# A change to a kernel

A Trainium2 kernel in raw Bass. Each change is traced through the code before it is run; then its result is given, and at the end why.

## The inputs

From the reference program:

~~~python
kernel_name = 'mk_metaformer_d2_conv_nchw256_r4_e4d76e'
~~~

The reference program's inputs, by name, type and shape:

~~~text
x: float32 [8, 64, 24, 24]
L0_conv_w11: float32 [32, 64]
L0_conv_g1: float32 [32]
L0_conv_b1: float32 [32]
L0_conv_m1: float32 [32]
L0_conv_v1: float32 [32]
L0_conv_w12: float32 [64, 496]
L0_conv_g2: float32 [64]
L0_conv_b2: float32 [64]
L0_conv_m2: float32 [64]
L0_conv_v2: float32 [64]
L0_conv_wfc: float32 [64, 128]
L0_conv_bfc: float32 [64]
L0_ffn_Wr: float32 [64, 8]
L0_ffn_br: float32 [8]
L0_ffn_W1: float32 [8, 64, 128]
L0_ffn_b1: float32 [8, 128]
L0_ffn_W2: float32 [8, 128, 64]
L0_ffn_b2: float32 [8, 64]
L0_ffn_gamma: float32 [64]
L0_ffn_beta: float32 [64]
L1_conv_w: float32 [64, 64, 3, 3]
L1_ffn_Wg: float32 [64, 8]
L1_ffn_bg: float32 [8]
L1_ffn_W1: float32 [8, 64, 256]
L1_ffn_b1: float32 [8, 256]
L1_ffn_W2: float32 [8, 256, 64]
L1_ffn_b2: float32 [8, 64]
~~~

## The kernel

This version passes the check below. Parts that the changes do not touch are left out, as marked.

~~~python
from contextlib import ExitStack
import numpy as np
import concourse.bass as bass
from concourse import mybir
BATCH, CH, HT, WD = 8, 64, 24, 24
PIX = HT * WD
MID = 32
EXP = 8
F0 = 128
F1 = 256
HID = F1 // 128
PAIRS = BATCH // 2
COLS = PAIRS * PIX
BANK = 384
TILE = 128
NT = COLS // TILE
NCH = COLS // BANK
GROUPS = 2
GCH = NCH // GROUPS
GCOLS = COLS // GROUPS
GN = 2 * NT // GROUPS
PIECES = 4
PIECE = BANK // PIECES
STATS = 3
STAT = BANK // STATS
HALFPIX = PIX // 2
ROWS = HT // 2
GT = 4
GRAMS = 4
TAPS = 9
PADW = WD + 2
PADN = (HT + 2) * PADW
CAPACITY = -(-BATCH * PIX * 5 // (4 * EXP))
UNITS = EXP * HID
TEAM = 2
TEAMS = EXP // TEAM
BLOCKS = F1 // 64
# ... lines 38 to 40 left out
ALU = mybir.AluOpType
ACT = mybir.ActivationFunctionType
AX = mybir.AxisListType.X
EARLY = {
# ... lines 45 to 51 left out
LATE = {
    "conv": TAPS * CH, "wg": 32, "bg": EXP, "order": EXP, "b1": UNITS, "b2": EXP,
    "w1": EXP * F1, "w2": UNITS * CH,
}
def places(table):
    out, at = {}, 0
    for name, n in table.items():
        out[name] = (at, at + n)
        at += n
    return out, at
def chunk(c):
    return slice(c * BANK, (c + 1) * BANK)
def chunks_for(p):
    return -(-(p + 1) * PIX // BANK)
def chunks_under(q):
    return -(-(SPANS[q][0] + SPANS[q][1]) // BANK)
def images_for(c):
    return -(-(c + 1) * BANK // PIX)
def images_in(c):
    return c * BANK // PIX
def pieces(c):
    out, a = [], c * BANK
    while a < (c + 1) * BANK:
        p, y0 = a // PIX, a % PIX // WD
        ny = min(HT - y0, ((c + 1) * BANK - a) // WD)
        out.append((p, y0, ny))
        a += ny * WD
    return out
RT_SUM, RT_L1, RT_SOFT1, RT_PICKED, RT_L2, RT_IDX, RT_HOT, RT_DIFF, RT_B1, RT_WD, RT_WB, RT_WDT, RT_B2 = 1, 3, 5, 11, 12, 13, 14, 16, 17, 20, 21, 23, 24
B1_AT, WEIGHT_AT, B2_AT = 400, 416, 432
GT_LOGITS, GT_APART, GT_ALL = 1, 10, 19
GATE_PIECES = 4
GATE_PIECE = BANK // GATE_PIECES
GATES_OUT = 16 * 2 * GATE_PIECES
FAR = 3e38
SPANS = [(0, 512), (512, 512), (1024, 512), (1536, 512), (2048, 256)]
STEPS = len(SPANS) * TEAMS * BLOCKS
RING = 2
HELD = 4
BOTH_FROM = 7
GATE_LOADS = [[(0, 2), (2, 4), (4, 8)]] + [[(0, 8)]] * (len(SPANS) - 1)
LN_BANK = [[6, 7, 5, 0, 1, 6], [4, 0, 5, 6, 7, 5]]
D1_BANK = [6, 6, 6, 6, 6, 2]
X1_BANK = [6, 6, 6, 2, 0, 2]
X1_EARLY = 3
HALFBANK = BANK // 2
BATCHES = [[[0], [1, 2], [3, 4, 5]], [[0, 1, 2], [3, 4, 5]]] + [[[0, 1, 2], [3, 4, 5]]] * 3
ROWS_AT = [0, 3, 6, 6, 6]
SUMS_BANK = [[6, 7, 0], [1, 1]]
AMP_BANK = [2, 3]
Y_BANK = [4, 0]
FC_BANK = [5, 1]
SLOTS = 8
GROUP_BANK = [0, 6]
CONV_PAIR = [1, 2, 3, 3]
LOGIT_BANK = [4, 6]
def batch_of(i, c):
    return next(b for b, cs in enumerate(BATCHES[i]) if c in cs)
ROOTED = [(0, 0), (0, 1), (0, 2), (1, 0), (1, 1), (2, 1), (3, 0), (3, 1), (4, 0)]
def rooted_by(i, b):
    return len([k for k in range(b + 1) if (i, k) in ROOTED])
def sums_bank(i, b):
    return SUMS_BANK[i][b] if i < 2 else ln_bank(i, BATCHES[i][b][1])
def same_bank(i, c):
    return max([k for k in range(c) if ln_bank(i, k) == ln_bank(i, c)], default=None)
def ln_bank(i, c):
    if (i, c) == (3, 2):
        return GROUP_BANK[1]
    return LN_BANK[i][c] if i < 2 else GROUP_BANK[c // GCH] + (c % GCH + i) % 2
def second_mixture():
    at = [(q, g, b) for q in range(len(SPANS)) for g in range(TEAMS) for b in range(BLOCKS)]
    out = [("hidden", *at[n]) for n in range(2)]
    for n in range(0, STEPS, 2):
        out += [("hidden", *at[k]) for k in range(n + 2, min(n + 4, STEPS))] + [("down", *at[k]) for k in (n, n + 1)]
    return out
ORDER = {
    "PE": """
        unread 9, center 0 0, center_bias, center 0 1, root 0 0, center 0 2, center 0 3, spread 0 0, root 0 1, amplify 0, center 0 4, center 0 5, spread 0 1, spread 0 2,
        l1 0, root 0 2, amplify 1, unread 4, spread 0 3, spread 0 4, spread 0 5, l1 1, products 0 0, amplify 2, products 0 1,
        products 0 2, l1 2, products 0 3, spread_l1 0, spread_l1 1, products 1 0, amplify 3, products 1 1, products 1 2, products 1 3, products 2 0, l1 3,
        products 2 1, amplify 4, products 2 2, fc_near 0, fc 0, spread_l1 2, l1 4, products 2 3, spread_l1 3, x1 0, products 3 0, amplify 5, products 3 1, fc_near 1, fc 1, products 3 2,
        products 3 3, x1 1, products 4 0, l1 5, products 4 1, fc_near 2, fc 2, products 4 2, products 4 3, x1 2, products 5 0, products 5 1, root 1 0, fc_near 3, fc 3,
        products 5 2, fc_near 4, products 5 3, fc_near 5, spread_l1 4, spread 1 0, spread_l1 5, spread 1 1, fc 4, spread 1 2, fc 5,
        root 1 1, x1 3, x1 4, spread 1 3, spread 1 4, spread 1 5, x1 5, route_logits, warm 2, route_loads, warm 2, route_picks, warm 2, first_bias, warm 1,
        hidden0 0, weights, hidden0 2, bias, down0 0 0, hidden0 4, down0 0 1, hidden0 6, down0 1 0, hidden0 8, down0 1 1, hidden0 10, root 2 0, down0 2 0, hidden0 12, down0 2 1, spread 2 0, spread 2 1, hidden0 14, spread 2 2,
        center 3 0, center 3 1, center 3 2, down0 3 0, down0 3 1, root 3 0, unread 3, root 2 1, spread 3 0, spread 3 1, spread 3 2, conv 0,
        spread 2 3, spread 2 4, conv 1, center 4 0, spread 2 5, center 3 3, center 4 1, center 4 2, center 3 4, root 4 0, center 3 5, unread 3, root 3 1,
        spread 4 0, spread 4 1, warm 2 1, spread 4 2, mix 1, logits 0 0, logits 0 1, mix 1, logits 0 2, mix 7, spread 3 3, spread 3 4,
        spread 3 5, mix 1, conv 2, mix 2, conv 3, mix 4, center 4 3, center 4 4, mix 2, center 4 5, mix 4, root 4 1, mix 6, spread 4 3, spread 4 4,
        mix 4, spread 4 5, mix 2, logits 1 0, logits 1 1, logits 1 2, mix 126,
    """,
    "ACT": """
        constants, moments 0 0, root 0 0, moments 0 1, moments 0 2, moments 0 3, root 0 1, amplify 0, center_bias, moments 0 4, moments 0 5, root 0 2, amplify 1, l1 0, amplify 2,
        l1 1, products 0 3, fc 0, l1 2, amplify 3, products 1 3, amplify 4, l1 3, moments 1 0, products 2 3, fc 1, x1 0, amplify 5, moments 1 1, products 3 3, fc 2, x1 1,
        l1 4, moments 1 2, fc 3, products 4 3, x1 2, l1 5, root 1 0, moments 1 3, products 5 3, fc 4, fc 5, square 1 4, copy 1 4, square 1 5, copy 1 5, root 1 1,
        x1 3, x1 4, x1 5,
        router, hidden0 0, hidden0 1, hidden0 2, hidden0 3, hidden0 4, hidden0 5, hidden0 6, hidden0 7,
        hidden0 8, hidden0 9, moments 2 0, moments 2 1, moments 2 2, hidden0 10, hidden0 11, hidden0 12, hidden0 13, hidden0 14, hidden0 15, table 0,
        moments 3 0, square 3 1, square 3 2, copy 3 1, copy 3 2, moments 2 3, root 3 0, moments 2 4, moments 2 5, root 2 1, moments 4 0, square 3 3,
        moments 4 1, square 4 2, copy 4 2, copy 3 3, root 4 0, moments 3 4, moments 3 5, root 3 1, table 1, mix 3, gate 0 2, mix 7, moments 4 3, moments 4 4,
        moments 4 5, mix 10, gate 1 2, mix 60,
    """,
    "DVE": """
        constants, root 0 0, spread 0 0, root 0 1, spread 0 1, spread 0 2, l1 0, root 0 2, shifted 0, shifted 1, l1 1, shifted 2, shifted 3, spread 0 3, shifted 4,
        shifted 5, spread 0 4, l1_split 0, shifted 6, shifted 7, spread 0 5, l1 2, l1_split 1, shifted 8, shifted 9, center_fc, spread_l1 0, shifted 10, shifted 11, shifted 12, shifted 13, l1_split 2,
        shifted 14, shifted 15, shifted 16, shifted 17, shifted 18, shifted 19, shifted 20, l1 3, shifted 21, shifted 22, shifted 23, spread_l1 1,
        shifted 24, l1_split 3, shifted 25, l1 4, shifted 26, shifted 27, spread_l1 2, shifted 28, shifted 29, shifted 30, shifted 31, shifted 32, shifted 33,
        shifted 34, spread_l1 3, shifted 35, shifted 36, shifted 37, l1_split 4, shifted 38, shifted 39, shifted 40, l1 5, shifted 41, shifted 42, shifted 43, shifted 44,
        shifted 45, shifted 46, l1_split 5, shifted 47, root 1 0, spread_l1 4, spread 1 0, spread_l1 5, spread 1 1, spread 1 2, center_w2, root 1 1,
        spread 1 3, spread 1 4, spread 1 5, router, select 0 1, select 1 0, down0 0 1, select 1 1, select 2 0, down0 1 1, select 2 1, root 2 0, spread 2 0, spread 2 1, spread 2 2, down0 2 1, down0 3 1, root 3 0, spread 3 0, spread 3 1, spread 3 2, root 2 1, conv 0, spread 2 3,
        spread 2 4, conv 1, spread 2 5, root 4 0, spread 4 0, spread 4 1, spread 4 2, root 3 1, gate 0 0, gate 0 1, gate 0 2, gate 0 3, turn_all 0,
        spread 3 3, spread 3 4, spread 3 5, conv 2, mix 1, conv 3, mix 1, root 4 1, mix 1, spread 4 3, spread 4 4, spread 4 5, mix 1, gate 1 0, gate 1 1,
        gate 1 2, gate 1 3, mix 1, turn_all 1, mix 15,
    """,
}
def order(engine):
    mix = iter([step for step in second_mixture()
                if engine == "PE" or (engine == "ACT" and step[0] == "hidden")
                or (engine == "DVE" and step[0] == "down" and step[3] == BLOCKS - 1)])
    out = []
    for entry in ORDER[engine].split(","):
        name, *at = entry.split() or [""]
        at = [int(a) for a in at]
        if name == "mix":
            out += [next(mix) for _ in range(at[0])]
        elif name:
            out.append((name, *at))
    return out
def build(nc, x, early_in, mix0_in, late_in, gates_hbm, out):
# ... lines 181 to 184 left out
    with ctx:
        def sb(name, shape, dt=F32):
            return ctx.enter_context(nc.sbuf_tensor(name, shape, dt))
        def sem(name):
            return ctx.enter_context(nc.semaphore(name))
# ... lines 190 to 192 left out
        def E(name, rows=128):
            return early[0:rows, at_e[name][0]:at_e[name][1]]
        def M(name, rows=128):
            return mix0[0:rows, at_m[name][0]:at_m[name][1]]
        def L(name, rows=128):
            return late[0:rows, at_l[name][0]:at_l[name][1]]
        X = sb("X", [128, COLS])
        D = sb("D", [128, COLS])
        Q = sb("Q", [128, COLS])
        N = sb("N", [128, COLS])
# ... lines 203 to 208 left out
        fill = sb("fill", [128, 128])
        eps = sb("eps", [128, 2])
        bnw = sb("bnw", [128, 8])
        unread = sb("unread", [128, 1])
# ... lines 213 to 246 left out
        T = [gB_odd[:, COLS + c * BANK:COLS + (c + 1) * BANK] if c < X1_EARLY
# ... lines 248 to 260 left out
        PS = ctx.enter_context(nc.psum_tensor("PS", [128, 8, 512], F32))
        def pair(k, n=BANK, lo=0, hi=128):
            return PS[lo:hi, 2 * k:2 * k + 2, 0:n]
        def psum(bank):
            return PS[:, bank, 0:BANK]
        def cols(t, c):
            return t[:, chunk(c)]
        def icols(t, p, lo=0, hi=128):
            return t[lo:hi, p * PIX:(p + 1) * PIX].rearrange("p (j n) -> p j n", j=2)
        def beside(bank):
            return PS[:, bank:bank + 2, 0:HALFBANK]
        def two(t):
            return t.rearrange("p (j n) -> p j n", j=2)
        x_in = [sem(f"x_in{i}") for i in range(PAIRS)]
        first_ld, rows_ld, early_ld, mix0_ld, late_ld = sem("first_ld"), sem("rows_ld"), sem("early_ld"), sem("mix0_ld"), sem("late_ld")
        filled, still, second_x = sem("filled"), sem("still"), sem("second_x")
# ... lines 277 to 279 left out
        root = sem("root")
        rows_zero, sel_zero, sel_done = sem("rows_zero"), sem("sel_zero"), sem("sel_done")
        LN = [{k: sem(f"ln{i}_{k}") for k in
# ... lines 283 to 290 left out
        y_scaled, y_act, x1_mm, x1_part, x1_done = sem("y_scaled"), sem("y_act"), sem("x1_mm"), sem("x1_part"), sem("x1_done")
# ... lines 292 to 295 left out
        f0_mm, f0_act, f0_out, f0_res = sem("f0_mm"), sem("f0_act"), sem("f0_out"), sem("f0_res")
# ... lines 297 to 306 left out
        def down_bank(m):
            return 6 if m >= BOTH_FROM and m % 2 else 4
        def ring(n):
            return (n + 1) % RING
        def hid(n, half):
            return h2[n // 2 % 2][:, 2 * (n % 2) + half, :]
        def hidden0_pair(n):
            return (0, 1, 3)[n % 3] if n < 10 else (1, 3)[n % 2]
        ov = out.rearrange("(h p) c y z -> h c p (y z)", h=2)
        xv = x.rearrange("(h p) c y z -> p h c (y z)", h=2)
        def landed_by(n):
            return 32 * (n // SLOTS + 1)
        def shift_group(queue, landed, c, t, parts):
            n = GT * c + t
            queue.wait_ge(amp_done, 2 * c + 2)
            if n >= SLOTS:
                queue.wait_ge(gram_done, 2 * (n - SLOTS) + 2)
            for s in parts:
                d = shift_of(t, s)
                rows = MID // 2 if d == MID // 2 else MID
                queue.dma_start(moved[MID * s:MID * s + rows, n % SLOTS, :, :], amp[64 * (s // 2) + d:64 * (s // 2) + d + rows, c, :, :]).then_inc(landed[n % SLOTS], 16)
        def chosen(engine, p, k, half):
            n = 2 * (2 * p + k) + half
            return engine.value_load(picki[0:1, n:n + 1], min_val=0, max_val=EXP - 1)
        def pick_w1(engine, p, k, half):
            rows = slice(64 * half, 64 * half + 64)
            e = chosen(engine, p, k, half)
            return engine.tensor_copy(w1sel[rows, p, k, :], M("w1").rearrange("p (e f) -> p e f", e=EXP)[rows, bass.ds(e, 1), :])
        block = ctx.enter_context(nc.Block())
        @block.sync
        def _(sp):
# ... lines 338 to 344 left out
            for c in range(NCH):
                for t in range(GT):
                    shift_group(sp, moved_in, c, t, (0, 1))
            sp.wait_ge(moved_sw[(GT * NCH - 1) % SLOTS], landed_by(GT * NCH - 1))
            sp.dma_start(late[:, :], late_in).then_inc(late_ld, 16)
            def gates_to_hbm(g):
                sp.wait_ge(gT_done, g + 1)
                for half in range(2):
                    dst = gates_hbm[EXP * half:EXP * half + EXP, GCOLS * g:GCOLS * (g + 1)].rearrange("e (c k n) -> k e c n", k=GATE_PIECES, n=GATE_PIECE)
                    for k in range(GATE_PIECES):
                        src = gT[32 * k:32 * k + EXP, GCH * GATE_PIECE * half:GCH * GATE_PIECE * (half + 1)].rearrange("e (c n) -> e c n", n=GATE_PIECE)
                        sp.dma_start(dst[k], src).then_inc(gates_out[g], 16)
                sp.wait_ge(gates_out[g], GATES_OUT)
            def gates_over_channels(q):
                a, n = SPANS[q]
                for k, (e0, e1) in enumerate(GATE_LOADS[q]):
                    for half in range(2):
                        src = gates_hbm[EXP * half + e0:EXP * half + e1, a:a + n].unsqueeze(0).to_broadcast([64, e1 - e0, n])
                        sp.dma_start(gB[q % 2][64 * half:64 * half + 64, e0:e1, 0:n], src).then_inc(gB_in[q][k], 16)
            def store(q):
                a, n = SPANS[q]
                sp.wait_ge(o_add, EXP * (q + 1))
                count = 0
                for p in range(a // PIX, -(-(a + n) // PIX)):
                    lo, hi = max(a, p * PIX), min(a + n, (p + 1) * PIX)
                    for half in range(2):
                        if half == 0 or q < len(SPANS) - 1:
                            sp.dma_start(ov[half][:, p, lo - p * PIX:hi - p * PIX], X[64 * half:64 * half + 64, lo:hi]).then_inc(stored, 16)
                        count += 1
                return count
# ... lines 375 to 387 left out
        def _(pe):
            spare = [(4, filled, 1)]
            def center(i, c):
                if i == 0:
                    pe.wait_ge(first_ld, 16)
                    for p in range(images_for(c)):
                        pe.wait_ge(x_in[p], 16 if p == 1 else 32)
                    if images_for(c) > 1:
                        pe.wait_ge(second_x, 16)
                    if same_bank(0, c) is not None:
                        pe.wait_ge(LN[0]["normed"], same_bank(0, c) + 1)
                else:
                    g, k = c // GCH, c % GCH
# ... lines 401 to 406 left out
                    if k < 2 and i > 2:
                        pe.wait_ge(LN[i - 1]["normed"], GCH * g + k + 2)
                    if (i, c) == (3, 2):
                        pe.wait_ge(f0_act, 4 * PAIRS)
                    elif k == 2:
                        pe.wait_ge(LN[i]["squared"], c - 1)
# ... lines 413 to 419 left out
                else:
                    pe.matmul(psum(ln_bank(i, c)), E("center")[:, 0:128], X[:, chunk(c)], start=True, stop=True).then_inc(LN[i]["centered"], 1)
            def center_bias():
                pe.wait_ge(first_ld, 16)
                pe.matmul(PS[:, 4, 0:1], E("center")[:, 0:128], E("bfc"), start=True, stop=True).then_inc(bias_mm, 1)
            def crossed(bank, w, src, c, start, stop):
                for j in range(2):
                    for half in range(2):
                        q = slice(64 * half, 64 * half + 64)
                        o = 64 * (half ^ j)
                        a = c * BANK + j * HALFBANK
                        mm = pe.matmul(PS[o:o + 64, bank + j, 0:HALFBANK], w[q], src[q, a:a + HALFBANK], start=start, stop=stop, skip_group_check=True)
                return mm
            def unread(n):
                bank, read, count = spare[-1]
                pe.wait_ge(filled, 1)
                pe.wait_ge(read, count)
                for _ in range(n):
                    pe.matmul(PS[:, bank, BANK:BANK + 128], fill[:, :], fill[:, :], start=len(spare) == 1, stop=True, skip_group_check=True)
            def warm(n, conv_read=0):
                pe.wait_ge(filled, 1)
                pe.wait_ge(first_ld, 16)
                pe.wait_ge(x1_part, NCH)
                if conv_read:
                    pe.wait_ge(x3_done, 1)
                for _ in range(n):
                    pe.matmul(PS[:, AMP_BANK[1], 0:256], fill[:, :], early[:, 0:256], start=True, stop=True, skip_group_check=True)
            def root_(i, b):
                cs = BATCHES[i][b]
                bank = sums_bank(i, b)
                pe.wait_ge(LN[i]["squared"], cs[-1] + 1)
                if i == 2:
                    pe.wait_ge(f0_act, (10, 4 * PAIRS)[b])
                for c in cs:
                    if i not in (1, 2) and ln_bank(i, c) == bank:
                        pe.wait_ge(LN[i]["copied"], c + 1)
                if i == 1:
                    pe.wait_ge(y_scaled, (4, NCH)[b])
                mean = E("piece_mean").rearrange("p (k m) -> p k m", k=STATS)
                for k in range(STATS):
                    for j, c in enumerate(cs):
                        a = c * BANK + k * STAT
                        mm = pe.matmul(PS[32 * j:32 * j + 32, bank, BANK:BANK + STAT], mean[:, k], Q[:, a:a + STAT],
                                       start=k == 0, stop=k == STATS - 1, skip_group_check=True)
                mm.then_inc(LN[i]["summed"], 1)
            def spread(i, c):
                b = batch_of(i, c)
                cs = BATCHES[i][b]
                if (i, c) == (0, 0):
                    pe.wait_ge(rows_zero, 1)
                    pe.wait_ge(sel_done, GCH)
                pe.wait_ge(LN[i]["inverted"], b + 1)
                if i != 2:
                    pe.wait_ge(LN[i]["copied"], cs[-1] + 1)
                if (i, c) == (2, GCH):
                    pe.wait_ge(LN[3]["normed"], GCH)
                if i == 1:
                    if c < 2:
                        pe.wait_ge(y_copied, c + 5)
                    elif c == 2:
                        pe.wait_ge(y_scaled, 5)
                    elif c == 5:
                        pe.wait_ge(LN[1]["normed"], 3)
                k = same_bank(i, c)
                if k in cs:
                    pe.wait_ge(LN[i]["normed"], k + 1)
                for k in range(STATS):
                    mm = pe.matmul(PS[:, ln_bank(i, c), k * STAT:(k + 1) * STAT], stat_sel[:, cs.index(c), k],
                                   rows[:, ROWS_AT[i] + b, :], start=True, stop=True, skip_group_check=True)
                mm.then_inc(LN[i]["spread"], 1)
            def amplify(c):
                pe.wait_ge(rows_ld, 16)
                pe.wait_ge(LN[0]["normed"], c + 1)
                if c > 0:
                    pe.wait_ge(amp_done, 2 * c)
                    pe.wait_ge(l1_max, c)
                for half in range(2):
                    q = slice(64 * half, 64 * half + 64)
                    pe.matmul(psum(AMP_BANK[half]), E("w11")[q], N[q, chunk(c)], start=True, stop=True).then_inc(amp_mm, 1)
            def l1(c):
                pe.wait_ge(early_ld, 16)
                pe.wait_ge(amp_done, 2 * c + 2)
                w = E("l1_sum").rearrange("p (k m) -> p k m", k=PIECES)
                for half in range(2):
                    for k in range(PIECES):
                        mm = pe.matmul(PS[32 * k:32 * k + 32, AMP_BANK[0], BANK:BANK + PIECE], w[:, half], amp[:, c, half, k * PIECE:(k + 1) * PIECE],
                                       start=half == 0, stop=half == 1, skip_group_check=True)
                mm.then_inc(l1_mm, 1)
                if c == NCH - 1:
                    spare.append((AMP_BANK[0], l1_max, NCH))
            def products(c, t):
                pe.wait_ge(gram_done, 8 * c + 2 * t + 2)
                if t == 0 and c == 0:
                    pe.wait_ge(bias_less, 1)
                elif t == 0 and c == 1:
                    pe.wait_ge(LN[0]["normed"], 4)
                elif t == 0 and c > 1:
                    pe.wait_ge(y_copied, c - 1)
# ... lines 518 to 522 left out
                if t == GT - 1 and Y_BANK[c % 2] == spare[-1][0]:
                    spare.append((4, y_copied, c + 1))
            def spread_l1(c):
                pe.wait_ge(l1_rows, c + 1)
                if c == 0:
                    pe.wait_ge(half_done, 1)
                    pe.wait_ge(gram_done, 2 * GT)
                if c < 2:
                    pe.wait_ge(LN[0]["normed"], (3, 5)[c])
                else:
                    pe.wait_ge(y_scaled, c - 1)
                if c == NCH - 1:
                    pe.wait_ge(LN[1]["rooted"], 1)
                for k in range(PIECES):
                    mm = pe.matmul(PS[:, FC_BANK[c % 2], k * PIECE:(k + 1) * PIECE], half_sel[:, k], rl1rows[:, c % 2, :], start=True, stop=True,
                                   skip_group_check=True)
                mm.then_inc(l1_bc, 1)
            def fc_near(c):
                pe.wait_ge(fc_less, 2)
                pe.wait_ge(LN[0]["copied"], c + 1)
                if c == 0:
                    pe.wait_ge(LN[0]["normed"], NCH)
                    pe.wait_ge(gram_done, 2 * GT)
                elif c < NCH - 1:
# ... lines 547 to 549 left out
                else:
                    pe.wait_ge(l1_max, NCH)
                    pe.wait_ge(amp_done, 2 * NCH)
                crossed(D1_BANK[c], E("ident64"), D, c, True, False)
                crossed(D1_BANK[c], wfc_less[:, 1, :], N, c, False, False)
            def fc(c):
                pe.wait_ge(y_act, c + 1)
                crossed(D1_BANK[c], wfc_less[:, 0, :], yraw, c, False, True).then_inc(LN[1]["centered"], 1)
            def x1(c):
                bank = X1_BANK[c]
                if c <= X1_EARLY:
                    pe.wait_ge(LN[1]["squared"], c + 1 if c < X1_EARLY else NCH)
                    pe.wait_ge(LN[1]["copied"], c + 1 if c < X1_EARLY else NCH)
                elif c == X1_EARLY + 1:
                    pe.wait_ge(LN[1]["normed"], 2)
                    pe.wait_ge(LN[1]["rooted"], 2)
                else:
                    pe.wait_ge(x1_part, c - 1)
                w = E("wfc").rearrange("p (k o) -> p k o", k=2)
                crossed(bank, w[:, 1], N, c, True, False)
                crossed(bank, w[:, 0], yraw, c, False, True).then_inc(x1_mm, 1)
            def route_logits():
                pe.wait_ge(mix0_ld, 16)
                pe.wait_ge(rt, RT_SUM)
                for a in range(2):
                    mm = pe.matmul(PS[0:8, 4, 0:8], msum[:, a, :], M("wr"), start=a == 0, stop=a == 1)
                mm.then_inc(rt_pe, 1)
            def route_loads():
                pe.wait_ge(rt, RT_SOFT1)
                pe.matmul(PS[0:8, 4, 8:16], M("ones8", 8)[:, 0:8], r8[:, 4, :], start=True, stop=True).then_inc(rt_pe, 1)
            def route_picks():
                pe.wait_ge(rt, RT_PICKED)
                pe.matmul(PS[:, 4, 16:32], M("ones8", 8), pickd[:, 0, :, :].rearrange("p b c -> p (b c)"),
                          start=True, stop=True).then_inc(rt_pe, 1)
            def first_bias():
                pe.wait_ge(rt, RT_HOT)
                pe.matmul(PS[:, 5, B1_AT:B1_AT + 2 * BATCH], M("b1", 8), hot[:, 0, :], start=True, stop=True, skip_group_check=True).then_inc(rt_pe, 1)
            def weights():
                pe.wait_ge(rt, RT_WD)
                pe.matmul(PS[:, 5, WEIGHT_AT:WEIGHT_AT + 2 * BATCH], M("ones8", 8), pickd[:, 1, :, :].rearrange("p b c -> p (b c)"),
                          start=True, stop=True, skip_group_check=True).then_inc(rt_pe, 1)
            def bias():
                pe.wait_ge(rt, RT_WDT)
                pe.wait_ge(w2_less, 4)
                for half in range(2):
                    mm = pe.matmul(PS[64 * half:64 * half + 64, 5, B2_AT:B2_AT + PAIRS], M("b2", 8), wdT[:, PAIRS * half:PAIRS * half + PAIRS],
                                   start=True, stop=True, skip_group_check=True)
                mm.then_inc(rt_pe, 1)
            def hidden0(n):
                p, k = n // 4, n // 2 % 2
                if n % 2:
                    return
                pe.wait_ge(first_w1, 1)
                pe.wait_ge(sel_w1, 2 * (2 * p + k) + 1)
                pe.wait_ge(LN[1]["normed"], chunks_for(p))
                same = [m for m in range(n) for half in range(2) if hidden0_pair(m) == hidden0_pair(n + half)]
                if same:
                    pe.wait_ge(f0_act, same[-1] + 1)
                if n < 8:
                    pe.wait_ge(LN[1]["normed"], NCH)
                    pe.wait_ge(x1_part, NCH)
                for j in range(2):
                    a = p * PIX + j * HALFPIX
# ... lines 613 to 618 left out
                if n == 0:
                    spare.append((4, rt, RT_IDX))
            def down0(p, k):
                pe.wait_ge(f0_act, 4 * p + 2 * k + 2)
                if p < PAIRS - 1:
                    pe.wait_ge(sel_w2, 2 * (2 * p + k) + 2)
# ... lines 625 to 639 left out
                if k == 1:
                    spare.append((4, f0_res, p + 1))
            def conv(p):
                pe.wait_ge(late_ld, 16)
                pe.wait_ge(LN[3]["normed"], chunks_for(p))
                if p == 0:
                    pe.wait_ge(f0_act, 4 * PAIRS)
                elif p == 1:
                    pe.wait_ge(f0_res, PAIRS)
                elif p == 2:
                    pe.wait_ge(LN[3]["normed"], NCH)
                else:
                    pe.wait_ge(x3_done, p)
# ... lines 653 to 666 left out
            def logits(g, k):
                pe.wait_ge(late_ld, 16)
                pe.wait_ge(x3_done, PAIRS // GROUPS * (g + 1))
                pe.wait_ge(LN[4]["normed"], GCH * (g + 1) if g else k + 1)
                for half in range(2):
                    at = slice(64 * half, 64 * half + 64)
                    for n in range(GATE_PIECES):
                        a = (GCH * g + k) * BANK + n * GATE_PIECE
                        mm = pe.matmul(PS[32 * n:32 * n + 32, LOGIT_BANK[g] + half, k * GATE_PIECE:(k + 1) * GATE_PIECE], L("wg")[at],
                                       N[at, a:a + GATE_PIECE], start=True, stop=True, skip_group_check=True)
                if k == GCH - 1:
                    mm.then_inc(lg_mm, 1)
            def hidden(q, g, b):
                n = (TEAMS * q + g) * BLOCKS + b
                a, w = SPANS[q]
                pe.wait_ge(late_ld, 16)
                pe.wait_ge(LN[4]["normed"], chunks_under(q))
                if n < RING:
                    pe.wait_ge(x3_done, PAIRS // GROUPS)
                    if n == 1:
                        pe.wait_ge(LN[4]["normed"], GCH)
                else:
                    pe.wait_ge(f1_act, n - RING + 1)
# ... lines 690 to 701 left out
                if b == 0:
                    last = [k for k in range(m) if down_bank(k) == down_bank(m)]
                    if last:
                        pe.wait_ge(o_mul, TEAM * (last[-1] + 1))
                    elif m == 0:
                        pe.wait_ge(x3_done, PAIRS // GROUPS)
                        pe.wait_ge(gt, GT_LOGITS)
                    else:
                        pe.wait_ge(gt, GT_ALL + GT_LOGITS)
                u = (BLOCKS * g + b) * CH
                for r in range(TEAM):
                    rows = slice(64 * r, 64 * r + 64)
                    for half in range(2):
                        mm = pe.matmul(PS[64 * half:64 * half + 64, down_bank(m) + r, 0:w], L("w2")[rows, u:u + CH],
                                       hid(n, half)[rows, 0:w], start=b == 0, stop=b == BLOCKS - 1, skip_group_check=True)
                mm.then_inc(f1_out, 1)
            part = {"center": center, "root": root_, "spread": spread, "amplify": amplify, "l1": l1,
                    "products": products, "spread_l1": spread_l1, "fc": fc, "fc_near": fc_near, "x1": x1, "center_bias": center_bias, "route_logits": route_logits, "route_loads": route_loads,
                    "route_picks": route_picks, "first_bias": first_bias, "weights": weights, "bias": bias, "unread": unread, "warm": warm, "hidden0": hidden0,
                    "down0": down0, "conv": conv, "logits": logits, "hidden": hidden,
                    "down": down}
            for name, *at in order("PE"):
                if name in part:
                    part[name](*at)
        @block.scalar
        def _(act):
            def load_table(function):
                act.activation(unread[:, :], eps[:, 0:1], function)
            def constants():
                for p in range(PAIRS):
                    act.dma_start(X[64:128, p * PIX:(p + 1) * PIX], xv[p, 1]).then_inc(x_in[p], 16)
                act.wait_ge(epsset, 1)
                load_table(ACT.Sqrt)
                act.wait_ge(first_ld, 16)
                act.activation(bnw[:, 0:1], E("bn1")[:, 3:4], ACT.Sqrt, bias=eps[:, 1:2]).then_inc(bn_a, 1)
                act.activation(bnw[:, 4:5], E("bn2")[:, 3:4], ACT.Sqrt, bias=eps[:, 1:2]).then_inc(bn_a, 1)
            def moments(i, c):
                if i == 2:
                    act.wait_ge(f0_res, images_for(c))
                    act.activation(cols(Q, c), cols(D, c), ACT.Square).then_inc(LN[2]["squared"], 1)
                    return
                square(i, c)
                copy(i, c)
            def square(i, c):
                act.wait_ge(LN[i]["centered"], c + 1)
                if i == 1:
                    act.activation(two(cols(Q, c)), beside(D1_BANK[c]), ACT.Square, bias=bfc_less[:, 0:1]).then_inc(LN[1]["squared"], 1)
                    return
                act.activation(cols(Q, c), psum(ln_bank(i, c)), ACT.Square).then_inc(LN[i]["squared"], 1)
            def copy(i, c):
                act.wait_ge(LN[i]["centered"], c + 1)
                if i == 1:
                    act.activation(two(cols(D, c)), beside(D1_BANK[c]), ACT.Identity, bias=bfc_less[:, 0:1]).then_inc(LN[1]["copied"], 1)
                    return
                act.activation(cols(D, c), psum(ln_bank(i, c)), ACT.Copy).then_inc(LN[i]["copied"], 1)
            def root_(i, b):
                n = 32 * len(BATCHES[i][b])
                e = 0 if i in (0, 3) else 1
                act.wait_ge(LN[i]["summed"], b + 1)
                act.activation(roots[0:n, ROWS_AT[i] + b, :], PS[0:n, sums_bank(i, b), BANK:BANK + STAT], ACT.Sqrt,
                               bias=eps[0:n, e:e + 1]).then_inc(LN[i]["rooted"], 1)
                if (i, b) == (1, 1):
                    load_table(ACT.Exp)
            def center_bias():
                act.wait_ge(bias_mm, 1)
                act.activation(bfc_less[:, :], PS[:, 4, 0:1], ACT.Copy).then_inc(bias_less, 1)
                act.wait_ge(bias_less, 1)
            def x1(c):
                act.wait_ge(x1_mm, c + 1)
                act.activation(two(T[c]), beside(X1_BANK[c]), ACT.Identity, bias=E("bfc")).then_inc(x1_part, 1)
            def table(function):
                load_table((ACT.Sqrt, ACT.Gelu)[function])
            def amplify(c):
                act.wait_ge(fold, 2)
                for half in range(2):
                    act.wait_ge(amp_mm, 2 * c + half + 1)
                    act.activation(amp[:, c, half, :], psum(AMP_BANK[half]), ACT.Relu, bias=bnw[:, 3:4],
                                   scale=bnw[:, 2:3]).then_inc(amp_done, 1)
            def l1(c):
                act.wait_ge(l1_inv, c + 1)
                act.activation(rl1sq[:, c % 2, :], rl1sq[:, c % 2, :], ACT.Square).then_inc(l1_sq, 1)
                act.wait_ge(l1_sq, c + 1)
                if c > 0:
                    act.wait_ge(l1_rows, c)
                act.activation(rl1high[:, :], rl1sq[:, c % 2, :], ACT.Copy, scale=E("stat_low")).then_inc(l1_high, 1)
            def products(c, t):
                if t == GT - 1:
                    act.wait_ge(y_mm, GT * (c + 1))
                    act.activation(cols(yraw, c), psum(Y_BANK[c % 2]), ACT.Copy).then_inc(y_copied, 1)
            def fc(c):
                act.wait_ge(y_scaled, c + 1)
                act.activation(cols(yraw, c), cols(yraw, c), ACT.Relu, bias=bnw[:, 7:8], scale=bnw[:, 6:7]).then_inc(y_act, 1)
            def router():
                act.wait_ge(rt, RT_L1)
                act.activation(r8[:, 3, :], r8[:, 0, :], ACT.Exp, bias=r8[:, 1, 0:1], accum_out=r8[:, 2, 0:1]).then_inc(rt_act, 1)
                act.wait_ge(rt, RT_L2)
                act.activation(r8[:, 7, :], r8[:, 6, :], ACT.Exp, accum_out=r8[:, 2, 1:2]).then_inc(rt_act, 1)
                load_table(ACT.Gelu)
                act.wait_ge(rt, RT_DIFF)
                act.activation(r8[:, 12, 1:2], r8[:, 12, 0:1], ACT.Tanh, scale=0.5).then_inc(rt_act, 1)
            def hidden0(n):
                p, k, half = n // 4, n // 2 % 2, n % 2
                act.wait_ge(f0_mm, n + 1)
                act.wait_ge(rt, RT_B1)
                if n >= 4:
                    act.wait_ge(f0_out, 2 * (p - 1) + k + 1)
                n_of = 2 * (PAIRS * half + p) + k
                act.activation(two(h0[:, 2 * k + half, :]), pair(hidden0_pair(n), HALFPIX), ACT.Gelu,
                               bias=b1sel[:, n_of:n_of + 1]).then_inc(f0_act, 1)
            def gate(g, k):
                if k == 2:
                    act.wait_ge(gt, GT_ALL * g + GT_APART)
                    act.activation(apart[:, 1, :], apart[:, 0, :], ACT.Tanh, scale=0.5).then_inc(gt_act, 1)
            def hidden(q, g, b):
                n = (TEAMS * q + g) * BLOCKS + b
                w = SPANS[q][1]
                act.wait_ge(late_ld, 16)
                if n < HELD:
                    act.wait_ge(f0_out, 2 * PAIRS)
                else:
                    act.wait_ge(f1_out, n - HELD + 1)
                act.wait_ge(f1_mm, n + 1)
                act.activation(h2[n // 2 % 2][:, 2 * (n % 2):2 * (n % 2) + 2, 0:w], pair(ring(n), w), ACT.Gelu,
                               bias=L("b1")[:, BLOCKS * g + b:BLOCKS * g + b + 1]).then_inc(f1_act, 1)
            part = {"constants": constants, "moments": moments, "square": square, "copy": copy, "root": root_, "table": table,
                    "amplify": amplify, "l1": l1,
# ... lines 828 to 890 left out
            def then(ins, s=rt):
                ins.then_inc(s, 1)
                step[s.name] = step.get(s.name, 0) + 1
                ve.wait_ge(s, step[s.name])
# ... lines 895 to 907 left out
            def root_(i, b):
                n = 32 * len(BATCHES[i][b])
                y = roots[0:n, ROWS_AT[i] + b, :]
                if (i, b) in ROOTED:
                    ve.wait_ge(LN[i]["rooted"], rooted_by(i, b))
                    then(ve.reciprocal(y, y), root)
                    high_and_low(i, b, n, y)
                    return
                ve.wait_ge(LN[i]["summed"], b + 1)
                src = PS[0:32 * GCH, sums_bank(i, b), BANK:BANK + STAT]
                then(ve.tensor_scalar(vary[:, :], src, 1e-6 if i == 3 else 1e-5, 64 / 9, ALU.add, ALU.mult), root)
                then(ve.tensor_scalar(y.bitcast(I32), vary[:, :].bitcast(I32), -0.5, float(0x5F3759DF), ALU.mult, ALU.add), root)
                then(ve.tensor_tensor(work[:, :], y, y, ALU.mult), root)
                then(ve.scalar_tensor_tensor(out=work[:, :], in0=work[:, :], scalar=-0.5, in1=vary[:, :],
                                             op0=ALU.mult, op1=ALU.mult), root)
                then(ve.scalar_tensor_tensor(out=y, in0=work[:, :], scalar=1.5, in1=y, op0=ALU.add, op1=ALU.mult), root)
                then(ve.tensor_tensor(work[:, :], y, y, ALU.mult), root)
                then(ve.tensor_tensor(work[:, :], work[:, :], vary[:, :], ALU.mult), root)
                then(ve.scalar_tensor_tensor(out=work[:, :], in0=work[:, :], scalar=-10 / 3, in1=work[:, :],
                                             op0=ALU.add, op1=ALU.mult), root)
                then(ve.scalar_tensor_tensor(out=y, in0=work[:, :], scalar=5.0, in1=y, op0=ALU.add, op1=ALU.mult), root)
                high_and_low(i, b, n, y)
            def high_and_low(i, b, n, y):
                then(ve.tensor_scalar(high[0:n], y, E("stat_low")[0:n], None, ALU.mult), root)
                ve.tensor_tensor(rows[0:n, ROWS_AT[i] + b, :], y, high[0:n].bitcast(F32), ALU.subtract).then_inc(LN[i]["inverted"], 1)
# ... lines 933 to 961 left out
                    ve.tensor_tensor(cols(N, c), psum(ln_bank(i, c)), cols(D, c), ALU.mult).then_inc(LN[i]["normed"], 1)
            def l1(c):
                ve.wait_ge(l1_mm, c + 1)
                if c > 0:
                    ve.wait_ge(l1_inv, c)
                if c > 1:
                    ve.wait_ge(l1_bc, c - 1)
                ve.tensor_scalar(rl1[:, :], PS[0:32 * PIECES, AMP_BANK[0], BANK:BANK + PIECE], 1e-12, None, ALU.max).then_inc(l1_max, 1)
                ve.wait_ge(l1_max, c + 1)
                q = rl1sq[:, c % 2, :]
                ve.reciprocal(q, rl1[:, :]).then_inc(l1_inv, 1)
            def l1_split(c):
                ve.wait_ge(l1_high, c + 1)
                if c > 1:
                    ve.wait_ge(l1_bc, c - 1)
                ve.tensor_tensor(rl1rows[:, c % 2, :], rl1sq[:, c % 2, :], rl1high[:, :].bitcast(F32), ALU.subtract).then_inc(l1_rows, 1)
            def shifted(n):
                c, t, half = n // 8, n // 2 % 4, n % 2
                k = GT * c + t
                ve.wait_ge(amp_done, 2 * c + 2)
                ve.wait_ge(moved_in[k % SLOTS], landed_by(k))
                ve.wait_ge(moved_sw[k % SLOTS], landed_by(k))
                src = moved[:, k % SLOTS, half, :]
                if k >= GRAMS:
                    ve.wait_ge(y_mm, k - GRAMS + 1)
                ve.tensor_tensor(gram[:, 2 * (k % GRAMS) + half, :], src, amp[:, c, half, :],
                                 ALU.mult).then_inc(gram_done, 1)
            def spread_l1(c):
                ve.wait_ge(y_copied, c + 1)
                ve.wait_ge(l1_bc, c + 1)
                ve.tensor_tensor(cols(yraw, c), psum(FC_BANK[c % 2]), cols(yraw, c), ALU.mult).then_inc(y_scaled, 1)
            def center_fc():
                ve.wait_ge(early_ld, 16)
                w = E("wfc").rearrange("p (k o) -> p k o", k=2)
                ve.tensor_reduce(fcsum[:, :], w, AX, ALU.add).then_inc(fc_less, 1)
                ve.wait_ge(fc_less, 1)
                ve.scalar_tensor_tensor(out=wfc_less[:, :, :], in0=fcsum[:, :].unsqueeze(2).to_broadcast([128, 2, CH]), scalar=-1.0 / CH,
                                        in1=w, op0=ALU.mult, op1=ALU.add).then_inc(fc_less, 1)
            def center_w2():
                ve.wait_ge(mix0_ld, 16)
                w2 = M("w2").rearrange("p (e n) -> p e n", e=EXP)
                ve.tensor_reduce(w2sum[:, 0:EXP], w2, AX, ALU.add).then_inc(w2_less, 1)
                ve.tensor_reduce(w2sum[0:8, EXP:EXP + 1], M("b2", 8), AX, ALU.add).then_inc(w2_less, 1)
                ve.wait_ge(w2_less, 2)
                ve.scalar_tensor_tensor(out=w2, in0=w2sum[:, 0:EXP].unsqueeze(2).to_broadcast([128, EXP, CH]), scalar=-1.0 / CH,
                                        in1=w2, op0=ALU.mult, op1=ALU.add).then_inc(w2_less, 1)
                ve.scalar_tensor_tensor(out=M("b2", 8), in0=w2sum[0:8, EXP:EXP + 1].to_broadcast([8, CH]), scalar=-1.0 / CH,
                                        in1=M("b2", 8), op0=ALU.mult, op1=ALU.add).then_inc(w2_less, 1)
# ... lines 1010 to 1069 left out
            def pick_w2(p, k, half, e):
                b = PAIRS * half + p
                w2 = M("w2").rearrange("p (e n) -> p e n", e=EXP)
                ve.tensor_scalar(w2sel[:, b, k, :], w2[:, bass.ds(e, 1), :], pickb[:, 2 * b + k:2 * b + k + 1], None, ALU.mult).then_inc(sel_w2, 1)
            def select(p, k):
                for half in range(2):
                    pick_w2(p, k, half, chosen(ve, p, k, half))
            def down0(p, k):
                if k == 1:
                    ve.wait_ge(f0_out, 2 * p + 2)
                    ve.scalar_tensor_tensor(out=icols(D, p), in0=pair(2, HALFPIX), scalar=b2sel[:, p:p + 1],
                                            in1=icols(N1, p), op0=ALU.add, op1=ALU.add).then_inc(f0_res, 1)
            def conv(p):
                ve.wait_ge(conv_mm, p + 1)
                for j in range(2):
                    a = p * PIX + j * HALFPIX
                    for lo, hi in ([(0, 128)], [(0, 64), (64, 128)])[j]:
                        o = 64 * j - lo if j else 0
                        last = ve.scalar_tensor_tensor(out=X[lo:hi, a:a + HALFPIX], in0=PS[o:o + hi - lo, 2 * CONV_PAIR[p] + j, 0:HALFPIX],
                                                       scalar=1.0 / TAPS, in1=X[lo:hi, a:a + HALFPIX], op0=ALU.mult, op1=ALU.add)
                last.then_inc(x3_done, 1)
# ... lines 1091 to 1132 left out
            def turn_all(g):
                ve.transpose(gT[:, :], gw_wide[:, :]).then_inc(gT_done, 1)
                ve.wait_ge(gT_done, g + 1)
# ... lines 1136 to 1161 left out
def halves(a):
    return np.concatenate([a, a], axis=0)
def column(v):
    return np.reshape(v, (-1, 1))
def blockdiag(a):
    out = np.zeros((128, 128), np.float32)
    out[0:64, 0:64] = a
    out[64:128, 64:128] = a
    return out
def pack(table, parts):
    at, n = places(table)
    out = np.zeros((128, n), np.float32)
    for name, (a, b) in at.items():
        part = np.asarray(parts[name])
        part = part.reshape(part.shape[0], -1)
        out[0:part.shape[0], a:b] = part
    return out
def shift_of(t, s):
    return GT * t + s + 1
def gram_weights(w12):
    first, second = np.triu_indices(MID, k=1)
    number = np.zeros((MID, MID), np.int64)
    number[first, second] = np.arange(len(first))
    out = np.zeros((128, GT, CH), np.float32)
    for t in range(GT):
        for s in range(4):
            d = shift_of(t, s)
            for i in range(MID if d < MID // 2 else MID // 2):
                j = (i + d) % MID
                out[MID * s + i, t] = w12[:, number[min(i, j), max(i, j)]]
    return out
# ... lines 1193 to 1249 left out
def kernel(**inputs):
    import concourse.bacc as bacc
    from concourse.bass_utils import run_bass_kernel_spmd
    v = {name: np.asarray(a) for name, a in inputs.items()}
    early, mix0, late = packed(v)
    arrays = {"x_in": np.ascontiguousarray(v["x"]), "early_in": early, "mix0_in": mix0, "late_in": late}
    nc = bacc.Bacc("TRN2", target_bir_lowering=False, num_devices=1)
    aps = [nc.dram_tensor(name, a.shape, F32, kind="ExternalInput").ap() for name, a in arrays.items()]
    out = nc.dram_tensor("out", (BATCH, CH, HT, WD), F32, kind="ExternalOutput").ap()
    gates_hbm = nc.dram_tensor("gates_hbm", (2 * EXP, COLS), F32, kind="Internal").ap()
    build(nc, *aps, gates_hbm, out)
    return run_bass_kernel_spmd(nc, [arrays], core_ids=[0]).results[0]["out"]
~~~

## The check

Each version is built for the chip and then run in the instruction-level simulator with its race detector on. The run must end, and the outputs must be finite and agree with the reference within bounds. A version can fail by a data race, a semaphore race, a deadlock, NaN or inf, wrong values, a read of memory that it has not written, or a refusal by the build. The simulator fills memory that was never written with NaN and refuses most reads of bytes that still belong to an earlier tile. The race detector takes semaphore waits and drains, with what follows from them, as order. Queue order serves between TensorE's matmuls and transposes, except in the row-tile case below; on another engine it does not order a compute instruction's write after an earlier compute instruction's read, whatever the distance. It also counts as data races, when nothing orders them, two engines on one PSUM bank and 32-partition quadrant, reads included; two matmuls from different row tiles of one tiling mode into one bank and quadrant; and two Pool instructions in which different Q7 cores both read or both write the same 16 partitions, the cores being counted from each operand's start partition. A wait on an engine's compute instruction covers its earlier compute instructions. Most reads of SBUF or PSUM bytes last written under another tensor's name are refused, padding included.

## Change 1, to the kernel above

~~~diff
--- before.py
+++ after.py
@@ -111,7 +111,7 @@
 def rooted_by(i, b):
     return len([k for k in range(b + 1) if (i, k) in ROOTED])
 def sums_bank(i, b):
-    return SUMS_BANK[i][b] if i < 2 else ln_bank(i, BATCHES[i][b][1])
+    return SUMS_BANK[i][b] if i < 2 else ln_bank(i, BATCHES[i][b][(i, b) != (3, 0)])
 def same_bank(i, c):
     return max([k for k in range(c) if ln_bank(i, k) == ln_bank(i, c)], default=None)
 def ln_bank(i, c):
@@ -131,11 +131,11 @@
         products 0 2, l1 2, products 0 3, spread_l1 0, spread_l1 1, products 1 0, amplify 3, products 1 1, products 1 2, products 1 3, products 2 0, l1 3,
         products 2 1, amplify 4, products 2 2, fc_near 0, fc 0, spread_l1 2, l1 4, products 2 3, spread_l1 3, x1 0, products 3 0, amplify 5, products 3 1, fc_near 1, fc 1, products 3 2,
         products 3 3, x1 1, products 4 0, l1 5, products 4 1, fc_near 2, fc 2, products 4 2, products 4 3, x1 2, products 5 0, products 5 1, root 1 0, fc_near 3, fc 3,
-        products 5 2, fc_near 4, products 5 3, fc_near 5, spread_l1 4, spread 1 0, spread_l1 5, spread 1 1, fc 4, spread 1 2, fc 5,
-        root 1 1, x1 3, x1 4, spread 1 3, spread 1 4, spread 1 5, x1 5, route_logits, warm 2, route_loads, warm 2, route_picks, warm 2, first_bias, warm 1,
+        products 5 2, fc_near 4, products 5 3, fc_near 5, spread_l1 4, spread 1 0, spread_l1 5, spread 1 1, fc 4, spread 1 2, fc 5, between 0 3,
+        root 1 1, x1 3, x1 4, between 1 2, spread 1 3, spread 1 4, spread 1 5, x1 5, between 1 3, route_logits, warm 2, route_loads, warm 2, route_picks, warm 2, first_bias, warm 1,
         hidden0 0, weights, hidden0 2, bias, down0 0 0, hidden0 4, down0 0 1, hidden0 6, down0 1 0, hidden0 8, down0 1 1, hidden0 10, root 2 0, down0 2 0, hidden0 12, down0 2 1, spread 2 0, spread 2 1, hidden0 14, spread 2 2,
-        center 3 0, center 3 1, center 3 2, down0 3 0, down0 3 1, root 3 0, unread 3, root 2 1, spread 3 0, spread 3 1, spread 3 2, conv 0,
-        spread 2 3, spread 2 4, conv 1, center 4 0, spread 2 5, center 3 3, center 4 1, center 4 2, center 3 4, root 4 0, center 3 5, unread 3, root 3 1,
+        down0 3 0, center 3 0, center 3 1, center 3 2, unread 2, root 3 0, down0 3 1, warm 1 2, spread 3 0, spread 3 1, spread 3 2, conv 0,
+        root 2 1, conv 1, spread 2 3, spread 2 4, center 4 0, spread 2 5, center 4 1, center 4 2, unread 3, root 4 0, center 3 3, center 3 4, center 3 5, root 3 1,
         spread 4 0, spread 4 1, warm 2 1, spread 4 2, mix 1, logits 0 0, logits 0 1, mix 1, logits 0 2, mix 7, spread 3 3, spread 3 4,
         spread 3 5, mix 1, conv 2, mix 2, conv 3, mix 4, center 4 3, center 4 4, mix 2, center 4 5, mix 4, root 4 1, mix 6, spread 4 3, spread 4 4,
         mix 4, spread 4 5, mix 2, logits 1 0, logits 1 1, logits 1 2, mix 126,
@@ -147,8 +147,8 @@
         x1 3, x1 4, x1 5,
         router, hidden0 0, hidden0 1, hidden0 2, hidden0 3, hidden0 4, hidden0 5, hidden0 6, hidden0 7,
         hidden0 8, hidden0 9, moments 2 0, moments 2 1, moments 2 2, hidden0 10, hidden0 11, hidden0 12, hidden0 13, hidden0 14, hidden0 15, table 0,
-        moments 3 0, square 3 1, square 3 2, copy 3 1, copy 3 2, moments 2 3, root 3 0, moments 2 4, moments 2 5, root 2 1, moments 4 0, square 3 3,
-        moments 4 1, square 4 2, copy 4 2, copy 3 3, root 4 0, moments 3 4, moments 3 5, root 3 1, table 1, mix 3, gate 0 2, mix 7, moments 4 3, moments 4 4,
+        moments 3 0, square 3 1, square 3 2, root 3 0, copy 3 1, copy 3 2, moments 2 3, moments 2 4, moments 2 5, root 2 1, moments 4 0,
+        moments 4 1, square 4 2, copy 4 2, root 4 0, moments 3 3, moments 3 4, moments 3 5, root 3 1, table 1, mix 3, gate 0 2, mix 7, moments 4 3, moments 4 4,
         moments 4 5, mix 10, gate 1 2, mix 60,
     """,
     "DVE": """
@@ -158,8 +158,8 @@
         shifted 24, l1_split 3, shifted 25, l1 4, shifted 26, shifted 27, spread_l1 2, shifted 28, shifted 29, shifted 30, shifted 31, shifted 32, shifted 33,
         shifted 34, spread_l1 3, shifted 35, shifted 36, shifted 37, l1_split 4, shifted 38, shifted 39, shifted 40, l1 5, shifted 41, shifted 42, shifted 43, shifted 44,
         shifted 45, shifted 46, l1_split 5, shifted 47, root 1 0, spread_l1 4, spread 1 0, spread_l1 5, spread 1 1, spread 1 2, center_w2, root 1 1,
-        spread 1 3, spread 1 4, spread 1 5, router, select 0 1, select 1 0, down0 0 1, select 1 1, select 2 0, down0 1 1, select 2 1, root 2 0, spread 2 0, spread 2 1, spread 2 2, down0 2 1, down0 3 1, root 3 0, spread 3 0, spread 3 1, spread 3 2, root 2 1, conv 0, spread 2 3,
-        spread 2 4, conv 1, spread 2 5, root 4 0, spread 4 0, spread 4 1, spread 4 2, root 3 1, gate 0 0, gate 0 1, gate 0 2, gate 0 3, turn_all 0,
+        spread 1 3, spread 1 4, spread 1 5, router, select 0 1, select 1 0, down0 0 1, select 1 1, select 2 0, down0 1 1, select 2 1, root 2 0, down0 2 1, spread 2 0, spread 2 1, spread 2 2, root 3 0, spread 3 0, spread 3 1, spread 3 2, down0 3 1, conv 0, root 2 1,
+        conv 1, spread 2 3, spread 2 4, spread 2 5, root 4 0, spread 4 0, spread 4 1, spread 4 2, root 3 1, gate 0 0, gate 0 1, gate 0 2, gate 0 3, turn_all 0,
         spread 3 3, spread 3 4, spread 3 5, conv 2, mix 1, conv 3, mix 1, root 4 1, mix 1, spread 4 3, spread 4 4, spread 4 5, mix 1, gate 1 0, gate 1 1,
         gate 1 2, gate 1 3, mix 1, turn_all 1, mix 15,
     """,
@@ -436,12 +436,23 @@
                 pe.wait_ge(read, count)
                 for _ in range(n):
                     pe.matmul(PS[:, bank, BANK:BANK + 128], fill[:, :], fill[:, :], start=len(spare) == 1, stop=True, skip_group_check=True)
+            def between(b, n):
+                pe.wait_ge(filled, 1)
+                pe.wait_ge(y_scaled, NCH)
+                if b == 0:
+                    pe.wait_ge(LN[1]["rooted"], rooted_by(1, 0))
+                else:
+                    pe.wait_ge(LN[1]["normed"], GCH)
+                for _ in range(n):
+                    pe.matmul(PS[:, (SUMS_BANK[1][0], LN_BANK[1][0])[b], BANK:BANK + 128], fill[:, :], fill[:, :], start=True, stop=True, skip_group_check=True)
             def warm(n, conv_read=0):
                 pe.wait_ge(filled, 1)
                 pe.wait_ge(first_ld, 16)
                 pe.wait_ge(x1_part, NCH)
-                if conv_read:
+                if conv_read == 1:
                     pe.wait_ge(x3_done, 1)
+                elif conv_read == 2:
+                    pe.wait_ge(f0_act, 4 * PAIRS)
                 for _ in range(n):
                     pe.matmul(PS[:, AMP_BANK[1], 0:256], fill[:, :], early[:, 0:256], start=True, stop=True, skip_group_check=True)
             def root_(i, b):
@@ -717,7 +728,7 @@
                 mm.then_inc(f1_out, 1)
             part = {"center": center, "root": root_, "spread": spread, "amplify": amplify, "l1": l1,
                     "products": products, "spread_l1": spread_l1, "fc": fc, "fc_near": fc_near, "x1": x1, "center_bias": center_bias, "route_logits": route_logits, "route_loads": route_loads,
-                    "route_picks": route_picks, "first_bias": first_bias, "weights": weights, "bias": bias, "unread": unread, "warm": warm, "hidden0": hidden0,
+                    "route_picks": route_picks, "first_bias": first_bias, "weights": weights, "bias": bias, "unread": unread, "between": between, "warm": warm, "hidden0": hidden0,
                     "down0": down0, "conv": conv, "logits": logits, "hidden": hidden,
                     "down": down}
             for name, *at in order("PE"):
~~~

### Trace

1. Hunks, in order.
- `sums_bank`: (3, 0) takes the bank of chunk 0, not chunk 1.
- PE order: `between 0 3`, `between 1 2`, `between 1 3` added. `down0 3 0` goes ahead of `center 3 0`, and `unread 2` and `warm 1 2` are new. `root 2 1` follows `conv 0`, `conv 1` precedes `spread 2 3`, and `center 3 3` and `center 3 4` follow `root 4 0`.
- ACT order: `root 3 0` before `copy 3 1`; `square 3 3` and `copy 3 3` become `moments 3 3` after `root 4 0`.
- DVE order: `down0 2 1` before `spread 2 0`, `down0 3 1` after `spread 3 2`, `root 2 1` after `conv 0`, `conv 1` before `spread 2 3`.
- New PE function `between` (banks 1 and 4, columns 384:512); `warm` gains `conv_read == 2`; `part` gains an entry.

2. Banks of LN 3 by `ln_bank`: c0→1, c1→0, c2→6, c3→7, c4→6, c5→7. So `sums_bank(3,0)` moves from 0 to 1, and (3,1) stays at 6. PE `root_` and ACT `root_` both call the function, so writer and reader agree.

3. Does `root 3 0` collide with ACT in bank 1? It waits for `squared` 3, and for the one chunk in bank 1, c0, for `copied` 1. ACT issues `moments 3 0` (square and copy), then `square 3 1` on bank 0 and `square 3 2` on bank 6, then `root 3 0`, which waits for `summed` 1. The later copies read banks 0 and 6. Bank 1 is quiet while PE writes. `spread 3 0` then writes bank 1 only after `inverted` 1, which follows ACT's read, and after `copied` 3. Its columns 0:384 were already copied when the sum's start cleared the bits.

4. `between 0 3`, bank 1. The readers before it are ACT `root 1 0` (`rooted` 1, and `rooted_by(1,0)` is 1) and DVE `spread_l1 5`, since `FC_BANK[1]` is 1 (`y_scaled` 6). Both are waited for. `root 1 1` next writes the same columns, starting at k=0. The PE work that the producers need, `spread_l1 5` and `root 1 0` among it, is all earlier on PE, so no cycle forms.

5. `between 1 n`, bank 4. Its last users are Y chunk 4, covered because `spread 1 0` waited for `y_copied` 5, and LN 1 chunk 0, read by DVE before `normed` 1. The wait is for `normed` 3. The DVE spreads 1 0, 1 1 and 1 2 precede `root 1 1` there, and PE issued their sources before `x1 3`. Spreads 1 3 to 1 5 use banks 6, 7, 5. `x1 4` uses 0 and 1, and `x1 5` uses 2 and 3. `route_logits` follows with its own start, so no open group is cleared.

6. `fill` is covered by `filled`. The operands are SBUF into PSUM, 128 columns ending at 512, inside one bank: legal.

7. `unread 2` now stands between `down0 3 0` and `down0 3 1`. Does it break the open sum in banks 4 and 5? At that trip `spare[-1]` is `(4, f0_res, 3)`, from `down0 2 1`. `start=len(spare) == 1` is False. The Trainium skill (PSUM) states that a matmul without `first_mm` clears no bits; columns 384:512 are disjoint from the sum's 0:288. So the partial sum survives.

8. Could DVE be reading bank 4 then? `f0_res` 3 ends `down0 2 1`, and DVE's `down0 3 1` waits for `f0_out` 8, which comes from a later matmul. That PE queue order is enough, as the same skill page has matmuls complete in program order.

9. `warm 1 2` writes bank 3. The last reader is ACT on pair 1, n=14, covered by `f0_act` 16. `conv 0` waits for the same count and overwrites. The old `warm 2 1` still takes the `x3_done` arm.

10. Deadlock, first stretch. DVE `root 2 0` needs PE `root 2 0`, which needs `squared` 3 and `f0_act` 10. `moments 2 2` needs `f0_res` 2, from the earlier `down0 1 1`. DVE `down0 2 1` needs `f0_out` 6, and PE's `down0 2 1` comes before `spread 2 0`. `hidden0 14` needs `f0_act` 14, and ACT n=12, 13 need `f0_out` 5. PE `down0 3 0` needs `f0_act` 14; any wait on `f0_res` 3 in the left-out lines is met, since DVE reaches `down0 2 1` first.

11. Middle stretch. `root 3 0` needs ACT `square 3 2`, after `hidden0 15`, which needs `f0_out` 6: met. PE `down0 3 1` precedes `spread 3 0`. That spread needs `copied` 3, from ACT `copy 3 2` before `moments 2 3`. DVE `down0 3 1` then supplies `f0_res` 4 for `moments 2 4` and `conv 1`. PE `root 2 1` waits for `squared` 6 and ACT runs `moments 2 3` to `2 5` without any need of it. ACT `root 2 1` needs `summed` 2, and DVE `root 2 1` comes after `conv 0`, already issued by PE.

12. Last stretch. DVE `conv 1` needs PE `conv 1`, just before `spread 2 3`. `spread 2 3` needs `inverted` 2 and LN 3 `normed` 3, both earlier on DVE. `center 4 1` and `4 2` come after DVE's `conv 1` is possible. `root 4 0` needs `squared` 3 and `copied` 2 of LN 4. `center 3 3` needs LN 2 `normed` 5 and `center 3 4` needs 6, from spreads before DVE `root 4 0`. `root 3 1` needs `moments 3 3` to `3 5`, which follow ACT `root 4 0`, itself supplied.

13. Shared slots: `ROWS_AT` is 6 for LN 2, 3 and 4. DVE `root 3 0` rewrites `rows` slot 6 after `spread 2 2` waited for PE. Slot 7 is LN 2's, and is rewritten by `root 3 1` after `spread 2 5`. `roots` slot 6 is rewritten by ACT `root 4 0`, after centers that required LN 3 `normed` 2. `high` is rewritten by DVE `root 2 1` only after spreads whose matmuls waited for `inverted`.

14. Does ACT overwrite Q or D early? `moments 3 3` needs `centered` 4, issued after PE `root 2 1` read Q and after `normed` 5 retired D chunk 3. `copy 3 1` and `3 2` write columns below 1152. The delayed `down0 3 1` writes D from 1728, and `moments 2 4` waits for `f0_res` 4.

15. `center 3 5` takes bank 7 of c3. The printed wait is `squared` 4; whether `copied` is also waited for stands in left-out lines. The old order parted the c3 square and copy further still, so the change does not widen this place.

16. `down0 3 1` reads `N1` after the spreads of LN 3. The definition of `N1` is left out; nothing printed ties its columns 1728:2304 to those writes. `unread 3` after `conv 1` leans on `center 4 1`'s left-out wait or a left-out `spare` entry, and its place after `center 4 2` keeps that.

17. Weighing: no certain or possible fault follows from printed lines. The riskiest new access is `unread 2` inside the open group of bank 4, closed by `start=len(spare) == 1` being False and by the `f0_res` 3 entry. The forecast is a pass, with leftover risk in the hidden center, conv and `N1` lines.

Verdict before the run: it passes the check (chance of passing: 85 in 100).

### Result

The version passed the check. It also gave the right result on a Trainium2 chip.

## Why change 1 passed

A near version failed with a data race:

~~~text
PsumBankConflict: PSUM bank conflict (core 0): Activation READ(PS) and the earlier PE WRITE(PS) both use PSUM bank 2, partitions 0-31, and nothing orders them: the earlier instruction is PE instruction #311 and engine Activation is only synchronized with PE instructions through #308.
Prior Instruction I-705 :  PE Matmult out=[dt.float32@PS_set+1408:[[4096, 128], [1, 128]]] in=[dt.float32@fill_set:[[128, 128], [1, 128]], dt.float32@fill_set:[[128, 128], [1, 128]]] start_tensor_calc=False stop_tensor_calc=True tile_size=(128, 128) tile_position=(0, 0) 
[cut]
~~~

From that version to this one (the hunks that bear on the fault; one other is left out):

~~~diff
--- before.py
+++ after.py
@@ -132,8 +132,8 @@
         products 2 1, amplify 4, products 2 2, fc_near 0, fc 0, spread_l1 2, l1 4, products 2 3, spread_l1 3, x1 0, products 3 0, amplify 5, products 3 1, fc_near 1, fc 1, products 3 2,
         products 3 3, x1 1, products 4 0, l1 5, products 4 1, fc_near 2, fc 2, products 4 2, products 4 3, x1 2, products 5 0, products 5 1, root 1 0, fc_near 3, fc 3,
-        products 5 2, fc_near 4, products 5 3, fc_near 5, spread_l1 4, spread 1 0, spread_l1 5, spread 1 1, fc 4, spread 1 2, fc 5, unread 3,
-        root 1 1, x1 3, x1 4, unread 2, spread 1 3, spread 1 4, spread 1 5, x1 5, unread 3, route_logits, warm 2, route_loads, warm 2, route_picks, warm 2, first_bias, warm 1,
+        products 5 2, fc_near 4, products 5 3, fc_near 5, spread_l1 4, spread 1 0, spread_l1 5, spread 1 1, fc 4, spread 1 2, fc 5, between 0 3,
+        root 1 1, x1 3, x1 4, between 1 2, spread 1 3, spread 1 4, spread 1 5, x1 5, between 1 3, route_logits, warm 2, route_loads, warm 2, route_picks, warm 2, first_bias, warm 1,
         hidden0 0, weights, hidden0 2, bias, down0 0 0, hidden0 4, down0 0 1, hidden0 6, down0 1 0, hidden0 8, down0 1 1, hidden0 10, root 2 0, down0 2 0, hidden0 12, down0 2 1, spread 2 0, spread 2 1, hidden0 14, spread 2 2,
-        down0 3 0, center 3 0, center 3 1, center 3 2, unread 2, root 3 0, down0 3 1, unread 4, spread 3 0, spread 3 1, spread 3 2, conv 0,
+        down0 3 0, center 3 0, center 3 1, center 3 2, unread 2, root 3 0, down0 3 1, warm 1 2, spread 3 0, spread 3 1, spread 3 2, conv 0,
         root 2 1, conv 1, spread 2 3, spread 2 4, center 4 0, spread 2 5, center 4 1, center 4 2, unread 3, root 4 0, center 3 3, center 3 4, center 3 5, root 3 1,
         spread 4 0, spread 4 1, warm 2 1, spread 4 2, mix 1, logits 0 0, logits 0 1, mix 1, logits 0 2, mix 7, spread 3 3, spread 3 4,
@@ -437,10 +437,21 @@
                 for _ in range(n):
                     pe.matmul(PS[:, bank, BANK:BANK + 128], fill[:, :], fill[:, :], start=len(spare) == 1, stop=True, skip_group_check=True)
+            def between(b, n):
+                pe.wait_ge(filled, 1)
+                pe.wait_ge(y_scaled, NCH)
+                if b == 0:
+                    pe.wait_ge(LN[1]["rooted"], rooted_by(1, 0))
+                else:
+                    pe.wait_ge(LN[1]["normed"], GCH)
+                for _ in range(n):
+                    pe.matmul(PS[:, (SUMS_BANK[1][0], LN_BANK[1][0])[b], BANK:BANK + 128], fill[:, :], fill[:, :], start=True, stop=True, skip_group_check=True)
             def warm(n, conv_read=0):
                 pe.wait_ge(filled, 1)
                 pe.wait_ge(first_ld, 16)
                 pe.wait_ge(x1_part, NCH)
-                if conv_read:
+                if conv_read == 1:
                     pe.wait_ge(x3_done, 1)
+                elif conv_read == 2:
+                    pe.wait_ge(f0_act, 4 * PAIRS)
                 for _ in range(n):
                     pe.matmul(PS[:, AMP_BANK[1], 0:256], fill[:, :], early[:, 0:256], start=True, stop=True, skip_group_check=True)
~~~

The easiest place to break is the filler after `fc 5`. In the near version it was `unread 3`. Once `l1 5` has run `spare.append((AMP_BANK[0], l1_max, NCH))`, `spare[-1]` names bank 2 until `hidden0 0`. Its `l1_max` wait covers only the bank's earlier readers: DVE in `l1 5` and, through the waits before it, ACT in `amplify 5`.

`D1_BANK[5]` is also 2, so ACT's `square 1 5` and `copy 1 5` read banks 2 and 3 after waiting for `centered`, which `fc 5` raises.

The message fits. PS+1408 is bank 2, column 384, with both inputs from `fill`. ACT is synchronized through PE #308, likely the last matmul of `fc 5`, and #311 is then the third filler.

Here `between 0 3` writes bank `SUMS_BANK[1][0]` = 1. Before it come `pe.wait_ge(y_scaled, NCH)`, covering DVE's read in `spread_l1 5`, and the `rooted` wait, covering ACT's read in `root 1 0`. `between 1` writes bank 4 after `normed` 3. These keep bank 2 out of reach while ACT reads it.

The deciding rule is that two engines on one PSUM bank and quadrant must be ordered, reads included. The message applies it and the Trainium skill's PSUM page states it.

The trace in hindsight. The forecast was right. Steps 4 and 5 decided it: they name the readers of banks 1 and 4 and the waits that cover them. Step 17 ranks `unread 2` in bank 4 as riskiest, while the near version failed on a filler in bank 2. The trace never says why bank 2 had to be avoided. Steps 15 and 16 rested on left-out lines (`center`, the definition of `N1`, possible `spare` entries), and step 10 allowed for unseen `down0` waits. The pass settles these doubts for the checker. The right result on the chip is reported separately.

To carry over. When filler matmuls are added to a PSUM bank, list every engine that reads that bank around the new position, and check that each reader is ordered with the filler, by the filler's own waits, by TensorE's earlier waits or by the reader's wait on a later matmul, not just the reader for which the bank was first declared spare.
